# A change to a kernel

A Trainium2 kernel in Tile. Each change is traced through the code before it is run; then its result is given, and at the end why.

## The inputs

From the reference program:

~~~python
kernel_name = 'mk_conv_preact_d2_conv_nhwc96_29db72'
~~~

The reference program's inputs, by name, type and shape:

~~~text
x: float32 [1, 64, 64, 96]
L0_conv_in_proj_w: float32 [96, 384]
L0_conv_conv_w: float32 [192, 1, 3, 3]
L0_conv_conv_b: float32 [192]
L0_conv_x_proj_w: float32 [192, 38]
L0_conv_dt_proj_w: float32 [6, 192]
L0_conv_dt_proj_b: float32 [192]
L0_conv_A_log: float32 [192, 16]
L0_conv_D_skip: float32 [192]
L0_conv_out_proj_w: float32 [192, 96]
L0_conv_ln_g: float32 [192]
L0_conv_ln_b: float32 [192]
L1_conv_W_in: float32 [384, 96]
L1_conv_conv_w: float32 [192, 3]
L1_conv_conv_b: float32 [192]
L1_conv_W_x: float32 [38, 192]
L1_conv_W_dt: float32 [192, 6]
L1_conv_b_dt: float32 [192]
L1_conv_A_log: float32 [192, 16]
L1_conv_D: float32 [192]
L1_conv_W_out: float32 [96, 192]
~~~

## The kernel

This version passes the check below. Parts that the changes do not touch are left out, as marked.

~~~python
import itertools
from contextlib import ExitStack
import numpy as np
import concourse.bass as bass
import concourse.tile as tile
from concourse import mybir
from concourse._compat import with_exitstack
from concourse.masks import make_identity
F32 = mybir.dt.float32
BF16 = mybir.dt.bfloat16
AF = mybir.ActivationFunctionType
ALU = mybir.AluOpType
PSUM = bass.MemoryType.PSUM
DRAM = bass.MemoryType.DRAM
H = W = 64
L = H * W
C = 96
DI = 192
NS = 16
R = 6
E = R + 2 * NS
P = 128
HALF = DI - P
GRP = 3
NB = 512
NCH = L // NB
CH = 1024
NSC = L // CH
GN_EPS = 1e-5
LN_EPS = 1e-5
UNITS = ([(n,) for n in range(NS)], [(n, n + NS // 2) for n in range(NS // 2)])
A_COL = (0, NS)
UNIT = len(UNITS[0]) + len(UNITS[1])
CW = CH + NB
B_ROWS, DT_ROW, C_ROW = 96, 96, 96 + R
ROWS = C_ROW + NS
CB, DTB, DSK, LNG, LNB, ALOG = 0, 2, 4, 6, 8, 10
NVEC = ALOG + NS + NS // 2
# ... lines 39 to 41 left out
    at = (nodes + 1) / 2
# ... lines 43 to 49 left out
DIRS = 4
WT = 192
WIN = WCLASS[0][2]
# ... lines 53 to 56 left out
    at = (nodes + 1) / 2
# ... lines 58 to 64 left out
LOG1P_S, LOG1P_Q = _log1p_quadratics()
# ... lines 66 to 68 left out
    found, at = [], 0
# ... lines 70 to 75 left out
    part, (step, n) = ap.ap
    return bass.AP(ap.tensor, ap.offset + (n - 1) * step, [list(part), [-step, n]])
def group_norm_scale(nc, sb, ps, grp, stats, name):
    mv = sb.tile([C, 2], F32, name=f"mv_{name}")
    nc.vector.bn_aggr(mv, stats)
    mean, dev, rstd = (sb.tile([C, 1], F32, name=f"{x}_{name}") for x in ("mean", "dev", "rstd"))
    p0 = ps.tile([C, 1], F32, tag="gn", name=f"gn0_{name}")
    nc.tensor.matmul(p0, grp, mv[:, 0:1], start=True, stop=True)
    nc.vector.tensor_scalar(mean, p0, 1.0 / GRP, None, ALU.mult)
    nc.vector.tensor_sub(dev, mv[:, 0:1], mean)
    nc.vector.scalar_tensor_tensor(dev, dev, dev, mv[:, 1:2], ALU.mult, ALU.add)
    p1 = ps.tile([C, 1], F32, tag="gn", name=f"gn1_{name}")
    nc.tensor.matmul(p1, grp, dev, start=True, stop=True)
    nc.vector.tensor_scalar(rstd, p1, 1.0 / GRP, GN_EPS, ALU.mult, ALU.add)
    nc.scalar.activation(rstd, rstd, AF.Sqrt)
    nc.vector.reciprocal(rstd, rstd)
    return mean, rstd
# ... lines 93 to 98 left out
    lay = {}
    lay["w_z"] = sb.tile([C, 2, P], F32, name=f"wz_{name}")
    nc.sync.dma_start(lay["w_z"], w_z)
    lay["dt_w"] = sb.tile([R, 2, P], F32, name=f"dtw_{name}")
    nc.sync.dma_start(lay["dt_w"], dt_w)
    for key, src, n in (("w_x", w_x, E), ("w_out", w_out, C)):
        lay[key] = [
            sb.tile([P, n], F32, name=f"{key}0_{name}"),
            sb.tile([HALF, n], F32, name=f"{key}1_{name}"),
        ]
# ... lines 109 to 112 left out
    lay = {}
    lay["vec"] = sb.tile([P, NVEC], F32, name="vec_1")
    nc.sync.dma_start(lay["vec"], vec)
    lay["A"] = minus_exp(nc, sb, lay["vec"], "1")
    lay["w_z"] = sb.tile([C, 2, P], F32, name="wz_1")
    nc.sync.dma_start(lay["w_z"], w_z)
    lay["dt_w"] = sb.tile([DT_ROW + R, 2, P], F32, name="dtw_1")
# ... lines 120 to 124 left out
        for to, src in ((raw, w_x), (w_o, w_out)):
# ... lines 126 to 132 left out
        for copy in range(3):
# ... lines 134 to 145 left out
    cw = sb.tile([C, taps, 2 * P], F32, name=f"cw_{name}")
# ... lines 147 to 153 left out
        col = bass.ts(c, NB)
        for t in range(2):
            pc = ps.tile([P, NB], F32, tag="conv", bufs=3, name=f"pc_{name}_{c}_{t}")
# ... lines 157 to 164 left out
        pd = ps.tile([E, NB], F32, tag="dbl", bufs=2, name=f"pd_{name}_{c}")
# ... lines 166 to 168 left out
    bias = lay["vec"][:, DTB + t : DTB + t + 1]
# ... lines 170 to 176 left out
            pv = ps.tile([P, NB], F32, tag="pv", name=f"pv_{name}_{c}")
            nc.tensor.matmul(pv, lay["dt_w"][:, t, :], low, start=True, stop=True)
# ... lines 179 to 188 left out
    share = P // len(states)
# ... lines 190 to 197 left out
        b, cc, da = [], [], []
        for c in range(NSC):
            b.append(pools["B"].tile([P, CH], F32, tag="B", name=f"B_{tag}_{c}"))
            load_states(nc, b[c], dbl_dram, R, states, c)
            cc.append(pools["C"].tile([P, CH], F32, tag="C", name=f"C_{tag}_{c}"))
            load_states(nc, cc[c], dbl_dram, R + NS, states, c)
            da.append(pools["dA"].tile([P, CH], F32, tag="dA", name=f"dA_{tag}_{c}"))
# ... lines 205 to 251 left out
        stats = sb.tile([C, NCH, nc.vector.BN_STATS_DIM], F32, name=f"stats0{name}")
# ... lines 253 to 255 left out
                nc.tensor.transpose(pt[:, bass.ts(j, P)], xt[:, c * (NB // P) + j, :], k["ident"])
# ... lines 257 to 260 left out
        rows = NB // W
# ... lines 262 to 273 left out
    cw = sb.tile([C, taps, 2 * P], F32, name=f"cw_{name}")
# ... lines 275 to 282 left out
    def __init__(self, of, tc, last=None):
        self.of, self.tc, self.engine, self.last = of, tc, last is not None, last or {}
# ... lines 285 to 304 left out
class Layer0:
    def __init__(self, nc, tc, k, lay, x, w_in, conv_w, w_out, x1, stats, dram, flag):
        self.raw, self.tc, self.nc = nc, tc, Ordered(nc, tc)
        self.k, self.lay, self.x, self.x1, self.stats = k, lay, x, x1, stats
        self.w_in, self.conv_w, self.w_out, self.dram, self.flag = w_in, conv_w, w_out, dram, flag
# ... lines 310 to 316 left out
        rows = self.x.rearrange("(p c) d -> p c d", c=n)
# ... lines 318 to 324 left out
        self.cw = sb.tile([C, 9, 2 * P], F32, name="cw_0")
# ... lines 326 to 331 left out
        self.taps = sb.tile([P, 9], F32, name="taps_0")
# ... lines 333 to 336 left out
        for hf in range(2):
            nc.sync.dma_start(self.w_o[self.half(hf), 1, 0:C], self.w_out[P:DI])
    def front(self, sb, ps):
        nc, k, x1 = self.nc, self.k, self.x1
        n = L // P
        stats = sb.tile([C, NCH, nc.vector.BN_STATS_DIM], F32, name="stats0")
# ... lines 343 to 345 left out
                nc.tensor.transpose(pt[:, j, :], self.xt[:, b * (NB // P) + j, :], k["ident"])
# ... lines 347 to 351 left out
        mean, rstd = group_norm_scale(nc, sb, ps, k["grp"], stats, "0")
        shift = sb.tile([C, 1], F32, name="shift0")
# ... lines 354 to 361 left out
        rows = NB // W
# ... lines 363 to 370 left out
        nc, lay, side = self.nc, self.lay, WT // H
        n = (side + 2) * (W + 2)
        work = sb.tile([P, 2 * CW], F32, tag="wg_0", name="window_work")
        xw, acc = work[:, 0 : 4 * n], work[:, 4 * n : 4 * n + DIRS * WT]
        for cols in range(2):
# ... lines 376 to 411 left out
        for cols in range(2):
            pw = ps.tile([P, 2, side, H], F32, tag="conv", bufs=3, name=f"pw_{cols}")
# ... lines 414 to 431 left out
        for cols in range(2):
# ... lines 433 to 438 left out
        for back in range(2):
# ... lines 440 to 445 left out
        nc, rows, side = self.nc, NB // W, WT // H
        made = []
        def evict():
            to, of = made.pop(0)
            nc.scalar.activation(to, of, AF.Identity, bias=self.lay["vec"][:, CB : CB + 1])
            self.convolved += 1
        for c in range(NCH):
            lo, hi = side if c == 0 else 0, rows - side if c == NCH - 1 else rows
            pc = ps.tile([P, NB], F32, tag="conv", bufs=3, name=f"pc_{c}")
# ... lines 455 to 471 left out
        nc, rows = self.nc, NB // W
        n = (rows + 2) // 2 * (W + 2)
        def project(c):
            px = ps.tile([P, 2, NB], F32, tag="px", name=f"px_{c}")
            for i in range(2):
                for hf in range(2):
                    at = ((2 * c + hf) * rows + i * (rows + 2) // 2) * (W + 2)
                    nc.tensor.matmul(
                        px[self.half(hf), i, 0:n], self.wi[:, P : P + HALF],
                        free(self.pad, (1, n), at=at), start=True, stop=True,
                    )
            xz = sb.tile([P, rows + 2, W + 2], F32, tag="xz", bufs=2, name=f"xz_{c}")
            nc.scalar.copy(free(xz, (n, 2), (1, n)), free(px, (NB, 2), (1, n)))
            return xz
# ... lines 486 to 514 left out
        nc, d4, rows = self.nc, self.k["d4"], WT
# ... lines 516 to 525 left out
        nc, k, lay, uw = self.nc, self.k, self.lay, self.uw
# ... lines 527 to 541 left out
        e, dt, acc, cum = ([None, None] for _ in range(4))
        for t in range(2):
            pv = ps.tile([P, 2, NB], F32, tag="pv", name=f"pvw_{t}")
# ... lines 545 to 567 left out
        def load(key, t):
            flat[key, t] = sb.tile(
                [P, n_cols[t]], F32, name=f"w{key}_{t}"
            )
            share = P // (1 + t)
            for i in range(1 + t):
                nc.sync.dma_start(
                    flat[key, t][i * share : (i + 1) * share, :],
                    rows_dram["BC".index(key), i : i + 1, 0 : n_cols[t]].to_broadcast(
                        [share, n_cols[t]]
                    ),
                )
# ... lines 580 to 586 left out
        last = list(e)
        for i, (_, b) in enumerate(LOG1P_Q):
# ... lines 589 to 605 left out
        da, g = (
            [sb.tile([P, (2 * CW, n_cols[1])[t]], F32, name=f"w{n}_{t}") for t in range(2)]
            for n in ("da", "g")
        )
# ... lines 610 to 644 left out
            nc.vector.tensor_mul(gate, gate, flat["B", t])
# ... lines 646 to 650 left out
            nc.vector.tensor_mul(gate, h, flat["C", t])
# ... lines 652 to 671 left out
        y1 = ps.tile([P, 2, NB], F32, tag="pv", name="wy_1")
# ... lines 673 to 688 left out
        self.z_tiles = [sb.tile([P, 2 * CW], F32, tag=f"w{n}_0", name=f"sz_{n}") for n in ("da", "g")]
    def check(self, sb, ps):
        nc, k, lay = self.nc, self.k, self.lay
# ... lines 692 to 706 left out
        pf = ps.tile([1, P], F32, tag="rows", name="pflag")
        nc.tensor.transpose(pf, worst[1], k["ident"])
# ... lines 709 to 726 left out
    def add_window1(self, y):
        for d in range(DIRS):
# ... lines 729 to 736 left out
            for hf in range(2):
# ... lines 738 to 741 left out
                src = free(
# ... lines 743 to 746 left out
    def sz(self, c):
        return self.z_tiles[c // 2][:, c % 2 * CW : (c % 2 + 1) * CW]
    def project_z(self, c, ps):
        nc, rows, w_z = self.nc, NB // W, self.lay["w_z"]
        for part in range(3):
            pz = ps.tile([P, NB], F32, tag="conv", bufs=3, name=f"pz0_{c}_{part}")
            for hf in (part,) if part < 2 else range(2):
                at = (2 * c + hf) * rows
                xn = self.pad[:, 1 + at : 1 + at + rows, 1 : W + 1]
# ... lines 756 to 762 left out
    def mean_rows(self, tiles, name):
        nc, mones = self.nc, self.k["mones"][0]
        rows = self.rows.tile([P, NB], F32, tag="rows", name=name)
        for t in range(2):
            for b in range(4):
                hf = b % 2
                part, col = (slice(0, P), hf * NB) if t == 0 else (self.half(hf), CH)
# ... lines 770 to 774 left out
    def spread(self, rows, c, name):
        nc, sel = self.nc, self.sel
        bc = self.bc.tile([P, 3, NB], F32, tag="bc", name=name)
        for t in range(2):
            for hf in range(2):
                to, m = (bc[:, hf, :], P) if t == 0 else (bc[self.half(hf), 2, :], HALF)
# ... lines 781 to 784 left out
    def tile(self, shape, name, c, bufs=2):
        return self.sb.tile(shape, F32, tag=name, bufs=bufs, name=f"{name}0_{c}")
    def out(self, c):
        for hf in range(2):
            self.out_half(c, hf)
    def out_half(self, c, hf):
        nc, v = self.nc, self.v[:, c, :]
        cols = slice(c * CH + hf * NB, c * CH + (hf + 1) * NB)
        po = self.po.tile([P, NB], F32, tag="po", name=f"po0_{c}_{hf}")
# ... lines 794 to 796 left out
        half = self.half(hf)
# ... lines 798 to 805 left out
    def deviation(self, pair):
        rows = self.mean_rows([self.sq[2 * pair], self.sq[2 * pair + 1]], f"pq_{pair}")
        self.rstd[pair] = dev = self.tile([P, NB], "dev", pair)
        self.nc.scalar.activation(dev, rows, AF.Sqrt, bias=self.k["ln_eps"])
    def inverse(self, pair):
        self.nc.vector.reciprocal(self.rstd[pair], self.rstd[pair])
    def scale(self, c):
        nc, vec = self.nc, self.lay["vec"]
        bc = self.spread(self.rstd[c // 2], c, f"br_{c}")
        parts = slice(0, CH), slice(CH, CW)
        for t, col in enumerate(parts):
# ... lines 817 to 820 left out
        for t, col in enumerate(parts):
# ... lines 822 to 825 left out
    def norm_and_out(self):
        self.mean, self.sq, self.rstd = {}, {}, {}
        for pair in range(2):
            rows = self.mean_rows([self.v[:, 2 * pair + i, :] for i in range(2)], f"pm_{pair}")
            self.mean[pair] = self.tile([P, NB], "mean", pair)
            self.nc.scalar.copy(self.mean[pair], rows)
        for step, at in (
            (self.center, 0), (self.center, 1), (self.center, 2), (self.deviation, 0),
            (self.center, 3), (self.inverse, 0), (self.scale, 0), (self.scale, 1),
            (self.deviation, 1), (self.inverse, 1), (self.out, 0), (self.scale, 2), (self.out, 1),
            (self.scale, 3), (self.out, 2),
        ):
# ... lines 838 to 840 left out
    def run(self, load):
        nc, tc, side = self.nc, self.tc, WT // H
        with ExitStack() as st:
# ... lines 844 to 847 left out
            cw = ExitStack()
            win = st.enter_context(tc.tile_pool(name="win", bufs=1))
# ... lines 850 to 855 left out
            ) as ps:
                load = load(nc)
# ... lines 858 to 879 left out
            work = self.windows(win, ps)
# ... lines 881 to 887 left out
            pools = [
# ... lines 889 to 896 left out
def layer0_general(nc, tc, k, lay, x, w_in, conv_w, u, xT_dram, dram, keep):
    dbl_rows = dram.tile([E, L], F32, name="dbl_rows")
    dbl_cols = dram.tile([E, L], F32, name="dbl_cols")
    with tc.tile_pool(name="a", bufs=1) as sb, tc.tile_pool(name="ap", bufs=1, space=PSUM) as ps:
        pad, norm = layer0_front(nc, tc, sb, keep, k, x, xT_dram, "g")
        rows = NB // W
        dbl = sb.tile([E, L], F32, name="dbl0")
        conv_in(
            nc, lay, u, sb, ps, w_in, conv_w, 9,
            lambda c, k: pad[:, c * rows + k // 3 : (c + 1) * rows + k // 3, k % 3 : k % 3 + W],
            dbl, "0",
        )
        nc.sync.dma_start(dbl_rows, dbl)
        dblc = sb.tile([E, L], F32, name="dblc")
        nc.vector.tensor_copy(
            dblc.rearrange("p (w h) -> p w h", h=H), dbl.rearrange("p (h w) -> p w h", w=W)
        )
        nc.scalar.dma_start(dbl_cols, dblc)
    for t in range(2):
        with tc.tile_pool(name=f"seq{t}", bufs=5) as seq:
            def seq_tile(name):
                return seq.tile([P, L], F32, tag="seq", name=f"{name}_{t}")
            def cumulate(dt, name):
                cf, cb = seq_tile(f"cf{name}"), seq_tile(f"cb{name}")
                one = k["ones"][:, 0:1].to_broadcast([P, L])
                nc.vector.tensor_tensor_scan(cf, one, dt, 0.0, ALU.mult, ALU.add)
                nc.vector.tensor_tensor_scan(
                    reverse(cb), one, reverse(dt), 0.0, ALU.mult, ALU.add
# ... lines 925 to 931 left out
            with ExitStack() as st:
                pools = {
                    k: st.enter_context(tc.tile_pool(name=f"{k}_{t}", bufs=n))
                    for k, n in (("B", 4), ("C", 4), ("dA", 4), ("g", 1), ("h", 2))
# ... lines 936 to 938 left out
                scan_tile(nc, lay, t, dt, w, gates, dbl_rows, k["fold"], k["gate_bias"], y, pools, f"r{t}")
                dtc, wc = seq_tile("dtc"), seq_tile("wc")
                for to, of in ((dtc, dt), (wc, w)):
                    nc.scalar.copy(
                        to.rearrange("p (w h) -> p w h", h=H), of.rearrange("p (h w) -> p w h", w=W)
                    )
                for c in range(NCH):
                    col = bass.ts(c, NB)
                    nc.vector.scalar_tensor_tensor(
                        u[:, t, col], u[:, t, col], k["d4"][:, t : t + 1], y[:, col], ALU.mult, ALU.add
# ... lines 949 to 951 left out
                scan_tile(nc, lay, t, dtc, wc, gates, dbl_cols, k["fold"], k["gate_bias"], y, pools, f"c{t}")
                for c in range(NCH):
                    nw = NB // H
                    view = u[:, t, :].rearrange("p (h w) -> p w h", w=W)[:, bass.ts(c, nw), :]
                    nc.vector.tensor_add(
                        view, view, y[:, bass.ts(c, NB)].rearrange("p (w h) -> p w h", h=H)
                    )
    return norm
def layer0_out(nc, tc, k, lay, u, mean0, rstd0, xT_dram, x1, stats):
    with tc.tile_pool(name="e", bufs=2) as sb, tc.tile_pool(name="ep", bufs=2, space=PSUM) as ps:
        gsc = [lay["vec"][:, LNG + t : LNG + t + 1] for t in range(2)]
        bsc = [lay["vec"][:, LNB + t : LNB + t + 1] for t in range(2)]
        mones = k["mones"]
        for c in range(NCH):
            col = bass.ts(c, NB)
            pm = ps.tile([P, NB], F32, tag="pm", name=f"pm_{c}")
            over_inner(nc, pm, mones, u[:, 0, col], u[0:HALF, 1, col])
            sq = sb.tile([P, 2, NB], F32, tag="sq", name=f"sq_{c}")
            for t in range(2):
                nc.vector.tensor_sub(u[:, t, col], u[:, t, col], pm)
                nc.scalar.activation(sq[:, t, :], u[:, t, col], AF.Square)
            pq = ps.tile([P, NB], F32, tag="pq", name=f"pq_{c}")
            over_inner(nc, pq, mones, sq[:, 0, :], sq[0:HALF, 1, :])
            sd = sb.tile([P, NB], F32, tag="sd", name=f"sd_{c}")
            nc.scalar.activation(sd, pq, AF.Sqrt, bias=k["ln_eps"])
            nc.vector.reciprocal(sd, sd)
            for t in range(2):
                nc.vector.scalar_tensor_tensor(
                    u[:, t, col], u[:, t, col], gsc[t], sd, ALU.mult, ALU.mult
                )
        for c in range(NCH):
            col = bass.ts(c, NB)
            xc = sb.tile([C, NB], F32, tag="xc", name=f"xc_{c}")
            nc.sync.dma_start(xc, xT_dram[:, col])
            xn = sb.tile([C, NB], F32, tag="xn", name=f"xn_{c}")
            nc.vector.tensor_scalar(xn, xc, mean0, rstd0, ALU.subtract, ALU.mult)
            for t in range(2):
                pz = ps.tile([P, NB], F32, tag="pz", name=f"pz0_{c}_{t}")
                nc.tensor.matmul(pz, lay["w_z"][:, t, :], xn, start=True, stop=True)
                sz = sb.tile([P, NB], F32, tag="sz", name=f"sz0_{c}_{t}")
                nc.scalar.activation(sz, pz, AF.Silu)
                nc.vector.scalar_tensor_tensor(
                    u[:, t, col], u[:, t, col], bsc[t], sz, ALU.add, ALU.mult
                )
            po = ps.tile([C, NB], F32, tag="po", name=f"po0_{c}")
            over_inner(nc, po, lay["w_out"], u[:, 0, col], u[0:HALF, 1, col])
            nc.vector.tensor_add(x1[:, col], po, xc)
            nc.vector.bn_stats(stats[:, c, :], x1[:, col])
class Layer1:
    def __init__(self, nc, tc, st, k, lay, w_in, conv_w, x1, stats, c_dram, out, g):
        self.k, self.lay, self.x1, self.c_dram, self.out = k, lay, x1, c_dram, out
        self.g = g
# ... lines 1004 to 1161 stand in the diff
        self.at, of = s, self.units[s]
        of["C"] = self.tile("C", [P, CH], "C")
        c, i = divmod(s, UNIT)
# ... lines 1165 to 1189 stand in the diff
        )
    def keep_last(self, s):
        i = s % UNIT
        self.nc.scalar.copy(self.last[:, i : i + 1], self.units[s]["h"][:, CH - 1 : CH])
# ... lines 1194 to 1224 stand in the diff
        of, col = self.chunks[c], (slice(0, CH), slice(CH, CW))[t]
        self.at = c
        if t == 0:
# ... lines 1228 to 1292 stand in the diff
                self.spread(s + 1)
            if 0 < s <= n - UNIT:
                self.keep_last(s - 1)
            if s + 2 < n:
                self.decay(s + 2)
            if s < n:
                self.scan(s)
            if 1 <= s <= n:
                self.times_c(s - 1)
            if s >= 2:
# ... lines 1303 to 1313 stand in the diff
    with ExitStack() as st:
        Layer1(nc, tc, st, k, lay, w_in, conv_w, x1, stats, c_dram, out, g).run()
@with_exitstack
def tile_kernel(
    ctx: ExitStack, tc: tile.TileContext, x, w_in0, w_z0, cw0, w_x0, dt_w0, w_out0, vec0,
    w_in1, w_z1, cw1, w_x1, dt_w1, w_out1, vec1, out,
):
    nc = tc.nc
    const = ctx.enter_context(tc.tile_pool(name="const", bufs=1))
    dram = ctx.enter_context(tc.tile_pool(name="dram", bufs=1, space=DRAM))
    k = {}
    k["ident"] = ident = const.tile([P, P], F32, name="ident")
    make_identity(nc, ident)
    both = const.tile([P, P], F32, name="both")
    nc.vector.tensor_copy(both, ident)
    nc.vector.tensor_add(both[:, 0:HALF], both[:, 0:HALF], ident[:, HALF:P])
    nc.vector.tensor_copy(both[:, HALF:P], both[:, 0:HALF])
    k["fold"] = (ident, both)
    k["grp"] = grp = const.tile([C, C], F32, name="grp")
    nc.gpsimd.memset(grp, 1.0)
    for sign, base in ((1, 0), (-1, GRP - 1)):
        nc.gpsimd.affine_select(
            out=grp, in_=grp, compare_op=ALU.is_ge, fill=0.0, base=base,
            pattern=[[-GRP * sign, C // GRP], [0, GRP]], channel_multiplier=sign,
        )
    k["ones"] = const.tile([P, 1], F32, name="ones")
    nc.gpsimd.memset(k["ones"], 1.0)
    mones = const.tile([P, P], F32, name="mones")
    nc.gpsimd.memset(mones, 1.0 / DI)
    k["mones"] = (mones, mones[0:HALF, :])
    k["gate_bias"] = const.tile([P, 1], F32, name="gate_bias")
# ... lines 1345 to 1347 left out
    k["quad"] = const.tile([P, len(LOG1P_Q)], F32, name="quad")
    for i, (a, _) in enumerate(LOG1P_Q):
        nc.gpsimd.memset(k["quad"][:, i : i + 1], a)
# ... lines 1351 to 1355 left out
    def load(nc):
        lay0["vec"] = const.tile([P, NVEC], F32, name="vec_0")
        nc.sync.dma_start(lay0["vec"], vec0)
        yield
        lay0["A"] = minus_exp(nc, const, lay0["vec"], "0")
        nc.scalar.activation(k["root"], k["ones"][:, 0:1], AF.Sqrt)
        k["d4"] = const.tile([P, 2], F32, name="d4")
        nc.vector.tensor_scalar(k["d4"], lay0["vec"][:, DSK : DSK + 2], 4.0, None, ALU.mult)
        yield
        lay0.update(load_layer(nc, const, w_z0, w_x0, dt_w0, w_out0, "0"))
        yield
        lay1.update(load_layer1(nc, const, vec1, w_z1, w_x1, dt_w1, w_out1))
        k["pick"] = pick = const.tile([B_ROWS, NS + NS // 2, P], BF16, name="pick")
        for r in range(0, B_ROWS, 32):
            rows = slice(r, r + 32)
            for first, n, at, cols in (
                (0, NS, 0, slice(0, P)),
                (0, NS // 2, NS, slice(0, HALF)),
                (NS // 2, NS // 2, NS, slice(HALF, P)),
            ):
                width = cols.stop - cols.start
                nc.gpsimd.tensor_copy(
                    pick[rows, at : at + n, cols],
                    free(ident[rows, :], (1, n), (0, width), at=r + first),
                )
        yield
    xT_dram = dram.tile([C, L], F32, name="xT_dram")
    c_dram = dram.tile([NS, L], F32, name="c_dram")
    flag = const.tile([1, 1], mybir.dt.int32, name="flag")
    flag_dram = dram.tile([1, 1], mybir.dt.int32, name="flag_dram")
    def run(general):
        g = "g" if general else ""
        with tc.tile_pool(name=f"one{g}", bufs=1) as one:
            x1 = one.tile([C, L], F32, name=f"x1{g}")
            stats = one.tile([C, NCH, nc.vector.BN_STATS_DIM], F32, name=f"stats1{g}")
            if general:
                with tc.tile_pool(name="res", bufs=1) as res:
# ... lines 1393 to 1396 left out
                    layer0_out(nc, tc, k, lay0, u, *norm, xT_dram, x1, stats)
            else:
                Layer0(
                    nc, tc, k, lay0, x, w_in0, cw0, w_out0, x1, stats, dram, flag
                ).run(load)
                nc.sync.dma_start(flag_dram, flag)
            layer1(nc, tc, k, lay1, w_in1, cw1, x1, stats, c_dram, out, g)
# ... lines 1404 to 1413 left out
def kernel(**inputs):
# ... lines 1415 to 1446 left out
    args.append(nc.dram_tensor("out_0", (L, C), F32, kind="ExternalOutput").ap())
# ... lines 1448 to 1451 left out
~~~

## The check

Each version is built for the chip and then run in the instruction-level simulator with its race detector on. The run must end, and the outputs must be finite and agree with the reference within bounds. A version can fail by a data race, a semaphore race, a deadlock, NaN or inf, wrong values, a read of memory that it has not written, or a refusal by the build. The simulator fills memory that was never written with NaN and refuses most reads of bytes that still belong to an earlier tile. Tile gives a tile its slot at its first write; tiles of one tag take their slots in the order in which the code first writes them, while other ready work may be reordered; a deadlock over slots is found when the kernel is built. The race detector takes semaphore waits and drains, with what follows from them, as order. Queue order serves between TensorE's matmuls and transposes, except in the row-tile case below; on another engine it does not order a compute instruction's write after an earlier compute instruction's read, whatever the distance. It also counts as data races, when nothing orders them, two engines on one PSUM bank and 32-partition quadrant, reads included; two matmuls from different row tiles of one tiling mode into one bank and quadrant; and two Pool instructions in which different Q7 cores both read or both write the same 16 partitions, the cores being counted from each operand's start partition. A wait on an engine's compute instruction covers its earlier compute instructions. Most reads of SBUF or PSUM bytes last written under another tensor's name are refused, padding included.

## Change 1, to the kernel above

~~~diff
--- before.py
+++ after.py
@@ -1004,158 +1004,172 @@
         self.pools = {
             n: st.enter_context(tc.tile_pool(name=f"{n}_1{g}", bufs=b))
             for n, b in (
-                ("fix", 1), ("xn", 1), ("uz", 2), ("sp", 1), ("dt", 2), ("dup", 2), ("dbl", 1),
-                ("parts", 2), ("split", 1), ("C", 6), ("dA", 4), ("h", 3), ("v", 1), ("ob", 2),
+                ("fix", 1), ("xn", 2), ("uz", 2), ("sp", 1), ("dt", 2), ("dup", 2), ("dbl", 1),
+                ("parts", 2), ("split", 1), ("C", 6), ("dA", 4), ("h", 3), ("v", 1), ("oc", 1), ("ob", 2),
             )
         }
         fix = self.pools["fix"]
         cw = tap_weights(nc, fix, w_in, conv_w, 3, f"1{g}")
         self.cw = cw
         with tc.tile_pool(name=f"gn1{g}", bufs=1, space=PSUM) as ps:
-            mean, self.rstd = group_norm_scale(nc, fix, ps, k["grp"], stats, f"1{g}")
+            self.mean, self.rstd = group_norm_scale(nc, fix, ps, k["grp"], stats, f"1{g}")
         self.shift = fix.tile([C, 1], F32, name=f"shift1{g}")
         nc.vector.scalar_tensor_tensor(
-            self.shift, mean, -1.0, self.rstd, ALU.mult, ALU.mult
+            self.shift, self.mean, -1.0, self.rstd, ALU.mult, ALU.mult
         )
         self.diag = fix.tile([P, 2, P], F32, name=f"diag{g}")
         for t in range(2):
-            nc.vector.tensor_scalar(
+            nc.gpsimd.tensor_scalar(
                 self.diag[:, t, :], k["ident"], lay["vec"][:, DSK + t : DSK + t + 1], None, ALU.mult
             )
         self.last = fix.tile([P, UNIT], F32, name=f"last{g}")
-        for n, b, width in (("f", 2, CH), ("y0", 1, CH), ("y1", 1, NB), ("misc", 1, NB)):
+        for n, b in (("f", 2), ("y0", 1), ("y1", 1), ("misc", 1)):
             self.pools[n] = st.enter_context(
                 tc.tile_pool(name=f"{n}_1{g}", bufs=b, space=PSUM)
             )
         self.nc = Ordered(nc, tc)
-        self.warm = True
     def tile(self, pool, shape, name, dtype=F32):
         return self.pools[pool].tile(shape, dtype, tag=name, name=f"{name}{self.g}_{self.at}")
-    def misc(self, shape, name):
-        if self.warm:
-            shape = [shape[0], CH // NB, *shape[1:]]
-            at = self.pools["f"].tile(shape, F32, tag="f", name=f"{name}{self.g}_{self.at}")
-            return at[:, 0]
-        return self.pools["misc"].tile(shape, F32, tag="misc", name=f"{name}{self.g}_{self.at}")
+    def misc(self, c, shape, name):
+        return self.pools["misc"].tile(shape, F32, tag="misc", name=f"{name}{self.g}_{c}")
     def half1(self, hf):
         return slice(hf * HALF, (hf + 1) * HALF)
-    def both_tiles(self, c, name, taps, evict):
-        nc = self.nc
-        for hf in range(2):
-            self.at = c
-            ps = self.misc([P, NB], f"{name}0{hf}")
-            for j, (w, xn) in enumerate(taps):
-                nc.tensor.matmul(
-                    ps, w[:, 0:P], xn[:, hf * NB : hf * NB + NB],
+    def part(self, q):
+        return slice(q * NB, (q + 1) * NB)
+    def vec(self, col, q):
+        t = q // 2
+        return self.lay["vec"][:, col + t : col + t + 1]
+    def product(self, ps, q, taps):
+        for j, (w, xn) in enumerate(taps):
+            for hf in (q,) if q < 2 else range(2):
+                self.nc.tensor.matmul(
+                    ps if q < 2 else ps[self.half1(hf), :],
+                    w[:, 0:P] if q < 2 else w[:, P : P + HALF], xn[:, self.part(hf)],
                     start=(j == 0), stop=(j == len(taps) - 1),
                 )
-            evict(0, slice(hf * NB, hf * NB + NB), ps)
-            yield
-        self.at = c
-        ps = self.misc([P, NB], f"{name}1")
-        for j, (w, xn) in enumerate(taps):
-            for hf in range(2):
-                nc.tensor.matmul(
-                    ps[self.half1(hf), :], w[:, P : P + HALF], xn[:, hf * NB : hf * NB + NB],
-                    start=(j == 0), stop=(j == len(taps) - 1),
-                )
-        evict(1, slice(CH, CW), ps)
-        yield
-    def front_u(self, c, of):
-        nc, lay = self.nc, self.lay
+                yield
+    def conv_taps(self, xn):
+        return [(self.cw[:, j, :], xn[:, j : j + CH]) for j in range(3)]
+    def z_taps(self, xn):
+        return [(self.lay["w_z"].rearrange("c t p -> c (t p)"), xn[:, 2 : 2 + CH])]
+    def dt_taps(self, dbl):
+        rows = slice(DT_ROW, DT_ROW + R)
+        return [(self.lay["dt_w"][rows].rearrange("r t p -> r (t p)"), dbl[rows, :])]
+    def front_x(self, c):
+        nc, of = self.nc, self.chunks[c]
         self.at = c
         of["xn"] = xn = self.tile("xn", [C, CH + 2], "xn")
-        back = 2 if c else 0
-        if not c:
-            nc.gpsimd.memset(xn[:, 0:2], 0.0)
         nc.scalar.activation(
-            xn[:, 2 - back :], self.x1[:, c * CH - back : (c + 1) * CH], AF.Identity,
+            xn, self.x1[:, c * CH - 2 : (c + 1) * CH], AF.Identity,
             scale=self.rstd, bias=self.shift,
         )
         of["u"] = u = self.tile("uz", [P, CW], "u")
         yield
-        def with_bias(t, col, ps):
-            nc.scalar.activation(
-                u[:, col], ps, AF.Identity, bias=lay["vec"][:, CB + t : CB + t + 1]
-            )
-        yield from self.both_tiles(
-            c, "pc", [(self.cw[:, j, :], xn[:, j : j + CH]) for j in range(3)], with_bias
-        )
-    def front_z(self, c, of):
+        for q in range(3):
+            ps = self.misc(c, [P, NB], f"pc{q}")
+            yield from self.product(ps, q, self.conv_taps(xn))
+            nc.scalar.activation(u[:, self.part(q)], ps, AF.Identity, bias=self.vec(CB, q))
+    def front_z(self, c):
+        of = self.chunks[c]
         self.at = c
-        of["sz"] = sz = self.tile("uz", [P, CW], "sz")
-        w_z = self.lay["w_z"].rearrange("c t p -> c (t p)")
-        yield from self.both_tiles(
-            c, "pz", [(w_z, of["xn"][:, 2 : 2 + CH])],
-            lambda t, col, ps: self.nc.scalar.copy(sz[:, col], ps),
-        )
+        of["sz"] = self.tile("uz", [P, CW], "sz")
+        for q in range(3):
+            ps = self.misc(c, [P, NB], f"pz{q}")
+            yield from self.product(ps, q, self.z_taps(of["xn"]))
+            self.nc.scalar.copy(of["sz"][:, self.part(q)], ps)
     def silu(self, *tiles):
         for a in tiles:
             self.nc.scalar.activation(a, a, AF.Silu)
-    def front_dbl(self, c, of):
-        nc, lay, u = self.nc, self.lay, of["u"]
+    def project(self, c, hf, ps):
+        nc, w_x, u = self.nc, self.lay["w_x"], self.chunks[c]["u"]
+        half = self.half1(hf)
+        nc.tensor.matmul(ps, w_x[0], u[:, self.part(hf)], start=True, stop=False)
+        yield
+        nc.tensor.matmul(ps, w_x[1][half, :], u[half, CH:CW], start=False, stop=True)
+        yield
+    def write_c(self, c, hf):
+        col = slice(c * CH + hf * NB, c * CH + (hf + 1) * NB)
+        self.nc.sync.dma_start(
+            self.c_dram[:, col], self.chunks[c]["dbl"][C_ROW : C_ROW + NS, self.part(hf)]
+        )
+    def front_dbl(self, c):
+        of = self.chunks[c]
         self.at = c
         of["dbl"] = dbl = self.tile("dbl", [ROWS, CH], "dbl")
         for hf in range(2):
-            self.at = c
-            ps = self.misc([ROWS, NB], f"pd{hf}")
-            half = self.half1(hf)
-            nc.tensor.matmul(
-                ps, lay["w_x"][0], u[:, hf * NB : hf * NB + NB], start=True, stop=False
-            )
-            nc.tensor.matmul(ps, lay["w_x"][1][half, :], u[half, CH:CW], start=False, stop=True)
-            nc.scalar.copy(dbl[:, hf * NB : hf * NB + NB], ps)
-            if hf:
-                nc.sync.dma_start(self.c_dram[:, bass.ts(c, CH)], dbl[C_ROW : C_ROW + NS, :])
-            yield
-    def front_v(self, c, of):
-        nc, lay, dbl = self.nc, self.lay, of["dbl"]
+            ps = self.misc(c, [ROWS, NB], f"pd{hf}")
+            yield from self.project(c, hf, ps)
+            self.nc.scalar.copy(dbl[:, self.part(hf)], ps)
+            self.write_c(c, hf)
+    def front_v(self, c):
+        nc, of = self.nc, self.chunks[c]
         self.at = c
         of["e"], of["dt"] = e, dt = self.tile("sp", [P, CW], "e"), self.tile("dt", [P, CW], "dt")
-        def v_parts(t, col, ps):
-            bias = lay["vec"][:, DTB + t : DTB + t + 1]
-            nc.scalar.activation(e[:, col], ps, AF.Abs, bias=bias)
-            nc.scalar.activation(dt[:, col], ps, AF.Relu, bias=bias)
-        rows = slice(DT_ROW, DT_ROW + R)
-        yield from self.both_tiles(
-            c, "pv", [(lay["dt_w"][rows].rearrange("r t p -> r (t p)"), dbl[rows, :])], v_parts
-        )
-    def front_dt(self, c, of):
-        nc, e, dt = self.nc, of["e"], of["dt"]
-        nc.scalar.activation(e, e, AF.Exp, scale=-1.0)
+        for q in range(3):
+            ps = self.misc(c, [P, NB], f"pv{q}")
+            yield from self.product(ps, q, self.dt_taps(of["dbl"]))
+            nc.scalar.activation(e[:, self.part(q)], ps, AF.Abs, bias=self.vec(DTB, q))
+            nc.scalar.activation(dt[:, self.part(q)], ps, AF.Relu, bias=self.vec(DTB, q))
+    def front_dt(self, c, *cols):
+        nc, of = self.nc, self.chunks[c]
+        e, dt = of["e"], of["dt"]
         self.at = c
-        acc, last = self.tile("sp", [P, CW], "acc"), e
+        if "acc" not in of:
+            of["acc"], of["q"] = self.tile("sp", [P, CW], "acc"), self.tile("sp", [P, CW], "q")
+        acc, q = of["acc"], of["q"]
+        for col in cols:
+            nc.scalar.activation(e[:, col], e[:, col], AF.Exp, scale=-1.0)
+        last = e
         for i, (_, b) in enumerate(LOG1P_Q):
-            self.at = f"{c}_{i}"
-            q = self.tile("sp", [P, CW], "q")
-            nc.scalar.activation(q, e, AF.Square, bias=self.k["quad"][:, i : i + 1])
-            nc.vector.scalar_tensor_tensor(acc, q, b, last, ALU.add, ALU.mult)
+            for col in cols:
+                nc.scalar.activation(
+                    q[:, col], e[:, col], AF.Square, bias=self.k["quad"][:, i : i + 1]
+                )
+            yield
+            for col in cols:
+                nc.vector.scalar_tensor_tensor(
+                    acc[:, col], q[:, col], b, last[:, col], ALU.add, ALU.mult
+                )
             last = acc
-            yield
-        nc.vector.scalar_tensor_tensor(dt, acc, LOG1P_S, dt, ALU.mult, ALU.add)
+        yield
+        for col in cols:
+            nc.vector.scalar_tensor_tensor(
+                dt[:, col], acc[:, col], LOG1P_S, dt[:, col], ALU.mult, ALU.add
+            )
+    def front_w(self, c, *cols, engine):
+        of = self.chunks[c]
+        if "w" not in of:
+            self.at = c
+            of["w"] = self.tile("dt", [P, CW], "w")
+        for col in cols:
+            engine.tensor_mul(of["w"][:, col], of["dt"][:, col], of["u"][:, col])
+    def front_dup(self, c):
+        of = self.chunks[c]
         self.at = c
-        w = self.tile("dt", [P, CW], "w")
-        (nc.gpsimd if c else nc.vector).tensor_mul(w, dt, of["u"])
-        dt1, w1 = self.tile("dup", [P, CH], "dt1"), self.tile("dup", [P, CH], "w1")
-        for to, src in ((dt1, dt), (w1, w)):
+        of["dup"] = {}
+        for name in ("dt", "w"):
+            of["dup"][name] = to = self.tile("dup", [P, CH], f"{name}1")
             for share in range(2):
                 for hf in range(2):
-                    nc.sync.dma_start(
-                        to[self.half1(share), hf * NB : hf * NB + NB], src[self.half1(hf), CH:CW]
-                    )
-        of["dts"], of["w"] = (dt[:, 0:CH], dt1), (w[:, 0:CH], w1)
-        yield
-    def front_b(self, c, of):
-        nc, dbl = self.nc, of["dbl"]
+                    self.nc.sync.dma_start(
+                        to[self.half1(share), self.part(hf)], of[name][self.half1(hf), CH:CW]
+                    )
+    def of_unit(self, name, s):
+        c, i = divmod(s, UNIT)
+        of = self.chunks[c]
+        return of[name][:, 0:CH] if i < NS else of["dup"][name]
+    def front_b(self, c):
+        nc, dbl = self.nc, self.chunks[c]["dbl"]
         self.at = c
-        of["B"] = parts = self.tile("parts", [B_ROWS, CH], "parts", BF16)
+        self.chunks[c]["B"] = parts = self.tile("parts", [B_ROWS, CH], "parts", BF16)
         rest = self.tile("split", [B_ROWS, CH], "rest")
         mid = self.tile("split", [B_ROWS, CH], "mid", BF16)
         nc.scalar.copy(parts, dbl[0:B_ROWS, :])
         nc.gpsimd.tensor_sub(rest, dbl[0:B_ROWS, :], parts)
         yield
-        nc.scalar.copy(parts[32:64, :], rest[32:64, :])
-        nc.scalar.copy(mid[64:96, :], rest[64:96, :])
+        on = nc.scalar.copy if c else nc.gpsimd.tensor_copy
+        on(mid[64:96, :], rest[64:96, :])
+        on(parts[32:64, :], rest[32:64, :])
         nc.gpsimd.tensor_sub(parts[64:96, :], rest[64:96, :], mid[64:96, :])
         yield
     def load(self, s):
@@ -1165,25 +1179,24 @@
         load_states(self.nc, of["C"], self.c_dram, 0, (UNITS[0] + UNITS[1])[i], c)
     def decay(self, s):
         self.at = s
-        c, i = divmod(s, UNIT)
+        i = s % UNIT
         self.units[s]["dA"] = da = self.tile("dA", [P, CH], "dA")
         self.nc.scalar.activation(
-            da, self.chunks[c]["dts"][i // NS], AF.Exp, scale=self.lay["A"][:, i : i + 1]
+            da, self.of_unit("dt", s), AF.Exp, scale=self.lay["A"][:, i : i + 1]
         )
     def spread(self, s):
         self.at = s
         c, i = divmod(s, UNIT)
         self.units[s]["f"] = f = self.tile("f", [P, CH], "f")
         for hf in range(2):
-            col = bass.ts(hf, NB)
             self.nc.tensor.matmul(
-                f[:, col], self.k["pick"][:, i, :], self.chunks[c]["B"][:, col],
-                start=True, stop=True,
+                f[:, self.part(hf)], self.k["pick"][:, i, :],
+                self.chunks[c]["B"][:, self.part(hf)], start=True, stop=True,
             )
     def scan(self, s):
         self.at, of = s, self.units[s]
         c, i = divmod(s, UNIT)
-        self.nc.vector.tensor_mul(of["f"], of["f"], self.chunks[c]["w"][i // NS])
+        self.nc.vector.tensor_mul(of["f"], of["f"], self.of_unit("w", s))
         of["h"] = self.tile("h", [P, CH], "h")
         self.nc.vector.tensor_tensor_scan(
             of["h"], of["dA"], of["f"], self.last[:, i : i + 1] if c else 0.0, ALU.mult, ALU.add
@@ -1194,31 +1207,31 @@
     def times_c(self, s):
         of = self.units[s]
         self.nc.gpsimd.tensor_mul(of["C"], of["C"], of["h"])
+    def skip(self, c, q):
+        of, self.at = self.chunks[c], c
+        if q == 0:
+            of["y0"] = self.tile("y0", [P, CH], "y0")
+        if q == 2:
+            of["y1"] = self.tile("y1", [P, NB], "y1")
+        self.nc.tensor.matmul(
+            of["y1"] if q == 2 else of["y0"][:, self.part(q)], self.diag[:, q // 2, :],
+            of["u"][:, self.part(q)], start=True, stop=False,
+        )
     def fold(self, s):
         nc, k, terms = self.nc, self.k, self.units[s]["C"]
         c, i = divmod(s, UNIT)
-        of, self.at = self.chunks[c], c
-        if i == 0:
-            of["y0"] = self.tile("y0", [P, CH], "y0")
-        if i == NS:
-            of["y1"] = self.tile("y1", [P, NB], "y1")
-            nc.tensor.matmul(
-                of["y1"], self.diag[:, 1, :], of["u"][:, CH:CW], start=True, stop=False
-            )
+        of = self.chunks[c]
         for hf in range(2):
-            col = bass.ts(hf, NB)
             if i == 0:
-                nc.tensor.matmul(
-                    of["y0"][:, col], self.diag[:, 0, :], of["u"][:, col], start=True, stop=False
-                )
+                self.skip(c, hf)
             if i < NS:
                 nc.tensor.matmul(
-                    of["y0"][:, col], k["fold"][0], terms[:, col],
+                    of["y0"][:, self.part(hf)], k["fold"][0], terms[:, self.part(hf)],
                     start=False, stop=(i == NS - 1),
                 )
             else:
                 nc.tensor.matmul(
-                    of["y1"][self.half1(hf), :], k["fold"][1][:, 0:HALF], terms[:, col],
+                    of["y1"][self.half1(hf), :], k["fold"][1][:, 0:HALF], terms[:, self.part(hf)],
                     start=False, stop=(i == UNIT - 1),
                 )
     def gate(self, c, t):
@@ -1228,65 +1241,164 @@
             of["v"] = self.tile("v", [P, CW], "v")
         self.nc.vector.tensor_mul(of["v"][:, col], of[f"y{t}"], of["sz"][:, col])
     def back(self, c):
-        nc, k, lay, of = self.nc, self.k, self.lay, self.chunks[c]
-        self.gate(c, 1)
-        v = of["v"]
-        yield
+        nc, k, w_out, v = self.nc, self.k, self.lay["w_out"], self.chunks[c]["v"]
         for hf in range(2):
-            self.at = c
-            po = self.misc([P, NB // P, C], f"po{hf}")
+            self.at = f"{c}_{hf}"
+            half, cols = self.half1(hf), slice(c * CH + hf * NB, c * CH + (hf + 1) * NB)
+            po = self.misc(c, [C, NB], f"po{hf}")
+            products = (
+                (k["ident"][0:C, 0:C], self.x1[:, cols]), (w_out[0], v[:, self.part(hf)]),
+                (w_out[1][half, :], v[half, CH:CW]),
+            )
+            for i, (w, of) in enumerate(products):
+                nc.tensor.matmul(po, w, of, start=(i == 0), stop=(i == 2))
+                yield
+            oc = self.tile("oc", [C, NB], "oc")
+            nc.scalar.copy(oc, po)
+            pt = self.misc(c, [P, NB // P, C], f"pt{hf}")
+            for j in range(NB // P):
+                nc.tensor.transpose(pt[:, j, :], oc[:, j * P : (j + 1) * P], k["ident"][0:C, 0:C])
+            yield
+            ob = self.tile("ob", [P, NB // P, C], "ob")
+            nc.scalar.copy(ob, pt)
+            nc.sync.dma_start(self.out[cols].rearrange("(k p) d -> p k d", p=P), ob)
+    def start(self):
+        nc, of = self.nc, self.chunks[0]
+        self.at = 0
+        xn = of["xn"] = self.tile("xn", [C, CH + 2], "xn")
+        nc.gpsimd.memset(xn[:, 0:2], 0.0)
+        nc.vector.tensor_scalar(
+            xn[:, 2 : 2 + NB], self.x1[:, 0:NB], self.mean, self.rstd, ALU.subtract, ALU.mult
+        )
+        nc.scalar.activation(
+            xn[:, 2 + NB :], self.x1[:, NB:CH], AF.Identity, scale=self.rstd, bias=self.shift
+        )
+        u = of["u"] = self.tile("uz", [P, CW], "u")
+        dbl = of["dbl"] = self.tile("dbl", [ROWS, CH], "dbl")
+        e, dt = of["e"], of["dt"] = self.tile("sp", [P, CW], "e"), self.tile("dt", [P, CW], "dt")
+        def bank(pool, shape, name):
+            self.at = name
+            return self.tile(pool, shape, pool)
+        pc = bank("f", [P, 2, NB], "pc")
+        pd = bank("f", [ROWS, 2, NB], "pd")
+        pv = bank("y0", [P, 2, NB], "pv")
+        pc1, pv1 = self.misc(0, [P, NB], "pc1"), bank("y1", [P, NB], "pv1")
+        def conv0(hf):
+            for _ in self.product(pc[:, hf], hf, self.conv_taps(xn)):
+                pass
+            nc.scalar.activation(
+                u[:, self.part(hf)], pc[:, hf], AF.Silu, bias=self.vec(CB, hf)
+            )
+        def conv1(hf):
             half = self.half1(hf)
-            for j in range(NB // P):
-                at = hf * NB + j * P
-                for i, (lhsT, rhs) in enumerate((
-                    (v[:, at : at + P], lay["w_out"][0]),
-                    (v[half, CH + j * P : CH + (j + 1) * P], lay["w_out"][1][half, :]),
-                    (self.x1[:, c * CH + at : c * CH + at + P], k["ident"][0:C, 0:C]),
-                )):
-                    nc.tensor.matmul(po[:, j, :], lhsT, rhs, start=(i == 0), stop=(i == 2))
-            ob = self.tile("ob", [P, NB // P, C], "ob")
-            nc.scalar.copy(ob, po)
-            nc.sync.dma_start(
-                self.out[c * CH + hf * NB : c * CH + (hf + 1) * NB].rearrange(
-                    "(k p) d -> p k d", p=P
-                ),
-                ob,
-            )
+            for j, (w, x) in enumerate(self.conv_taps(xn)):
+                nc.tensor.matmul(
+                    pc1[half, :], w[:, P : P + HALF], x[:, self.part(hf)],
+                    start=(j == 0), stop=(j == 2),
+                )
+            nc.scalar.activation(
+                u[half, CH:CW], pc1[half, :], AF.Silu, bias=self.vec(CB, 2)[half, :]
+            )
+        def project(hf):
+            for _ in self.project(0, hf, pd[:, hf]):
+                pass
+            nc.vector.tensor_copy(dbl[:, self.part(hf)], pd[:, hf])
+            self.write_c(0, hf)
+        def v(q):
+            ps = pv[:, q] if q < 2 else pv1
+            for _ in self.product(ps, q, self.dt_taps(dbl)):
+                pass
+            nc.scalar.activation(e[:, self.part(q)], ps, AF.Abs, bias=self.vec(DTB, q))
+            nc.vector.tensor_scalar(
+                dt[:, self.part(q)], ps, self.vec(DTB, q), 0.0, ALU.add, ALU.max
+            )
+        conv0(0)
+        conv1(0)
+        conv0(1)
+        project(0)
+        conv1(1)
+        v(0)
+        project(1)
+        v(1)
+        for s in range(3):
+            self.load(s)
+        work = self.front_b(0)
+        next(work)
+        v(2)
+        pz = bank("f", [P, 2, NB], "pz")
+        for q in range(2):
+            for _ in self.product(pz[:, q], q, self.z_taps(xn)):
+                pass
+        pz1 = self.misc(0, [P, NB], "pz1")
+        for _ in self.product(pz1, 2, self.z_taps(xn)):
+            pass
+        for _ in work:
+            pass
+        tile0 = self.part(0), self.part(1)
+        for _ in self.front_dt(0, *tile0):
+            pass
+        self.front_w(0, *tile0, engine=nc.vector)
+        for s in range(2):
+            self.decay(s)
+        self.at = 0
+        sz = of["sz"] = self.tile("uz", [P, CW], "sz")
+        for q in range(3):
+            nc.scalar.copy(sz[:, self.part(q)], pz[:, q] if q < 2 else pz1)
+    def late(self):
+        tile1 = self.part(2)
+        yield from self.front_dt(0, tile1)
+        self.front_w(0, tile1, engine=self.nc.gpsimd)
+        yield
+        self.front_dup(0)
+        yield
+    def together(self, *works):
+        for _ in itertools.zip_longest(*works):
             yield
     def between(self, c):
-        yield from () if c + 1 == NSC else self.front_u(c + 1, self.chunks[c + 1])
+        of, more = self.chunks[c], c + 1 < NSC
+        if c == 0:
+            yield from self.together(self.late(), self.front_x(1))
+        elif more:
+            yield from self.conv
+        else:
+            yield
+            yield
+        self.silu(*((self.chunks[c + 1]["u"],) if more else ()), of["sz"])
         if c:
-            yield from self.back(c - 1)
-        if c + 1 < NSC:
-            after, this = self.chunks[c + 1], self.chunks[c]
-            yield from self.front_z(c + 1, after)
-            self.silu(after["u"], after["sz"], *(() if c else (this["sz"],)))
-            yield from self.front_dbl(c + 1, after)
-            yield from self.front_v(c + 1, after)
-            yield from self.front_dt(c + 1, after)
-            yield from self.front_b(c + 1, after)
+            self.gate(c - 1, 1)
+        if more:
+            yield from self.front_z(c + 1)
+            yield from self.front_dbl(c + 1)
+        self.skip(c, 2)
+        yield
+        back = self.back(c - 1) if c else ()
+        if more:
+            yield from self.together(self.front_v(c + 1), self.front_b(c + 1))
+            yield from self.together(self.front_softplus(c + 1), back)
+        else:
+            yield from back
+        if c + 2 < NSC:
+            self.conv = self.front_x(c + 2)
+            yield from itertools.islice(self.conv, 10)
+    def front_softplus(self, c):
+        yield from self.front_dt(c, slice(0, CW))
+        self.front_w(c, slice(0, CW), engine=self.nc.gpsimd)
+        yield
+        self.front_dup(c)
+        yield
     def run(self):
         n = NSC * UNIT
         self.chunks = [{} for _ in range(NSC)]
         self.units = [{} for _ in range(n)]
-        of = self.chunks[0]
-        for step in (self.front_u(0, of),):
-            for _ in step:
-                pass
-        self.silu(of["u"])
-        for step in (self.front_dbl, self.front_b, self.front_v, self.front_dt, self.front_z):
-            for _ in step(0, of):
-                pass
-        self.warm = False
-        for s in range(3):
-            self.load(s)
-        for s in range(2):
-            self.decay(s)
+        self.start()
         self.spread(0)
         for s in range(n + 2):
             c, i = divmod(s, UNIT)
-            if i == 0 and c < NSC:
-                work = self.between(c)
+            if c < NSC:
+                if i == 0:
+                    work = self.between(c)
+                for _ in range(2 if c == 0 or i % 2 else 1):
+                    next(work, None)
             if s + 3 < n:
                 self.load(s + 3)
             if s + 1 < n:
@@ -1303,11 +1415,10 @@
                 self.fold(s - 2)
             if i == NS + 2:
                 self.gate(c, 0)
-            if c < NSC and i >= (0 if c + 1 < NSC else 3):
-                next(work, None)
             if i == UNIT - 1:
                 for _ in work:
                     pass
+        self.gate(NSC - 1, 1)
         for _ in self.back(NSC - 1):
             pass
 def layer1(nc, tc, k, lay, w_in, conv_w, x1, stats, c_dram, out, g):
~~~

### Trace

1. Hunks in order.
 - Pools: `xn` goes to 2 bufs and `oc` is new. PSUM `f` 2, `y0`, `y1` and `misc` have 1 buf each.
 - `diag` moves to gpsimd, and `misc` takes the chunk and loses its warm form.
 - `both_tiles` becomes `product`, which yields after each matmul. `front_*` is cut into generators over `part(q)`, and `write_c` stores C by halves.
 - `front_dt` takes column lists. `front_w`, `front_dup` and `of_unit` replace the old tuples.
 - `front_b` copies move to gpsimd for chunk 0. `spread` and `scan` get renamed operands. `skip` is cut out of `fold`.
 - `back` computes [C, NB], copies it to `oc`, transposes and stores.
 - `start`, `late`, `together`, a new `between` and a new pace of `next(work)` in `run` are added. `gate(NSC - 1, 1)` comes before the last `back`.

2. PSUM banks. `f` is [P, 1024] fp32, 2 banks, with 2 bufs: 4. `y0` takes 2, `y1` 1 and `misc` 1. The sum is 8, which is all of PSUM. `pt` is 4·96·4 = 1536 bytes and fits one bank.

3. SBUF bytes per partition.
 - Layer 1 pools by tag: xn 8256, u and sz 24576, e, acc and q 18432, dt and w 24576, dt1 and w1 16384, dbl 4096, parts 4096, rest and mid 6144, C 24576, dA 16384, h 12288, v 6144, oc 2048, ob 3072. Sum: 171072.
 - `x1` and `stats` add 16576. The const tiles that can be named add about 16000, of which `pick` is 6144. `fix` adds about 4350.
 - The total is about 208000 against about 212,800. The remaining temporaries of `tap_weights` and `load_layer1` are in left-out lines, so the total cannot be finished. No refusal follows from the printed lines.

4. Operands in `start`. `nc.vector.tensor_scalar(... self.mean, self.rstd, ALU.subtract, ALU.mult)` has two fp32 [C, 1] scalars, one dtype. `nc.vector.tensor_copy(dbl..., pd)` and the add/max on `pv` each have one PSUM tensor input and write SBUF. The gpsimd `diag`, `front_b` and `front_w` operands are all SBUF. The Trainium skill bars GpSimd from PSUM, and none of these touches it.

5. Slots in `start`. `f` holds pc, pd, then pz in pc's slot after both conv activations. `spread(0)` takes pd's slot, whose reads end in `project(1)`. `spread(1)` takes pz's slot, read out by the `sz` copies at the end of `start`. `misc` holds pc1, then pz1 after `conv1(1)`. `y0` holds pv and `y1` holds pv1, both read by `v(0..2)` before any `skip`. Every earlier tile's last access precedes the next tile's first write.

6. Could a load read C rows before they are stored? The yields must be counted.
 - `front_x`: 1 + 3 + 3 + 6 = 13. `front_z` and `front_v` have one tap each: 1 + 1 + 2 = 4. `front_dbl`: 4. `front_b`: 2. `back`: 8. `front_softplus`: N + 3, with N = len(LOG1P_Q), not printed.
 - Chunk 0 makes 2 calls per trip. `write_c(1, 1)` runs at call 13 + 4 + 4 + 1 = 22, so i = 10, and the load of unit 24 is at i = 21.
 - For c = 1, 2 the calls run 1, 2, 1, 2: 34 by i = 22. `islice(self.conv, 10)` leaves 3 yields, so `write_c` completes at call 12. `dt` is final at call 18 + N, before the `decay` at i = 22 for any N up to 16.
 These readers follow their writers.

7. `misc` across chunks. The ten yields leave `pc2` after three of its six matmuls. The next `between` begins with `yield from self.conv`, so no other `misc` tile cuts in. In the `together` of softplus and `back`, only `back` uses `misc`. Within `back`, `po` is copied to `oc` before `pt`, and `pt` to `ob` before the next `po`. That order closes it.

8. `u` and `xn` reuse. `front_x(c + 2)` takes the slots of chunk c. `xn(c)` is last read in `front_z(c)`, and chunk 0's by the z products in `start`. `u(c)` is last read by `skip(c, 2)`, which `between(c)` runs before its tail. Both come before the new write.

9. `y1` has one slot. Does `gate(c - 1, 1)` come after the last fold of chunk c - 1, and does `skip(c, 2)` come after that gate? In `run` the `next(work)` calls stand above the fold of the same trip. UNIT = 16 + 8 = 24, and unit 24c - 1 is folded by `self.fold(s - 2)` at s = 24c + 1, i = 1.
 - c = 1: three yields remain in `self.conv`. Calls 1 (i = 0) and 2, 3 (i = 1) return them. Call 4, at i = 2, runs the silu and `gate(0, 1)`. Fold 23 was issued in trip i = 1, so it is in time.
 - c = 2: the same 3 yields, with the gate at i = 2 after fold 47.
 - c = 3: `more` is false, since NSC = 4096/1024 = 4. The branch is `yield`, `yield`, only two. Call 1 at i = 0 takes the first. At s = 73, i = 1, `range(2 if c == 0 or i % 2 else 1)` makes two calls. Call 2 takes the second, and call 3 runs `self.silu(of["sz"])`, `self.gate(2, 1)` and `self.skip(3, 2)`. Only afterwards does the same trip reach `self.fold(71)`, chunk 2's last unit with `stop=(i == UNIT - 1)`.

10. What follows from that order. `gate(2, 1)` reads chunk 2's `y1` without unit 71's product. Then `skip(3, 2)` does `of["y1"] = self.tile("y1", [P, NB], "y1")` and writes it as the first matmul of the new tile. The pool has `("y1", 1)`. The slot is free only when every access to the chunk 2 tile has ended, and `fold(71)` still writes that tile through `self.chunks[2]["y1"]`. `fold(71)` is a later TensorE instruction than `skip(3, 2)`.

11. Can the scheduler lift `fold(71)` over the skip? All of the work that `Layer1` issues in `run` goes through `self.nc = Ordered(nc, tc)`. Its body is left out, but its name and its `last` table per engine indicate that it chains each engine's instructions in code order. With that chain, the skip waits for the slot, the slot waits for `fold(71)`, and `fold(71)` waits for the skip on TensorE: a cycle, found at build. Without the chain the fold could go first, but the gate's earlier read would still lose unit 71. Either way the version does not survive.

12. The remaining places. `y0`: `gate(c, 0)` at i = 18 follows fold unit 15 at i = 17, and the next `skip(c + 1, 0)` comes at the next chunk's unit 0. The last `gate(3, 1)` follows the loop, after fold 95. `v(2)` is gated at part 0 (i = 18 of chunk 2), and `back(2)` reads it before `v(3)`, which is first written at i = 18 of chunk 3. `back(2)` starts at call 4, i = 2, and ends around i = 8.

13. Weighing. The one fault is the short last branch of `between`: two yields where chunks 1 and 2 have three, so the gate and the skip come one trip's fold too early. It holds on every run. With one `y1` slot and TensorE kept in code order, the cycle is met at build, before any value is computed. A failure at the gate's early read is the second choice, should the order not be enforced. The forecast is a deadlock over the `y1` slot.

Verdict before the run: it deadlocks (chance of passing: 4 in 100).

### Result

The version deadlocked.

~~~text
DeadlockException: Deadlock detected!
Tile y1_3_2571 (needed by I-2572, InstMatmult from kernel.py::294) is waiting for a slot of tag 'y1' of pool 'y1_1' (bufs=1); all of that tag's slots are held by y1_2_2230.
Tile C_77_2588 (needed by I-2589, InstDMACopy from kernel.py::294) is waiting for a slot of tag 'C' of pool 'C_1' (bufs=6); all of that tag's slots are held by C_71_2498, C_72_2513, C_73_2527, C_74_2541, C_75_2555, C_76_2573.
If the tiles on a line above must be live at the same time, raise bufs= for their tag or give some of them another tag.
  line 1559, in kernel: with tile.TileContext(nc) as tc:
~~~

## Trying a fix

Step 9 found this fault and step 10 its effect. `y1_3_2571`, first written by I-2572, is the tile of `skip(3, 2)`; the holder `y1_2_2230` still awaits `fold(71)`. `C_71` to `C_76` are held behind it, so `C_77` waits too. The last branch of `between` needs a third yield.

~~~diff
--- before.py
+++ after.py
@@ -1364,4 +1364,5 @@
             yield
             yield
+            yield
         self.silu(*((self.chunks[c + 1]["u"],) if more else ()), of["sz"])
         if c:
~~~

In chunk 3, calls 1 to 3 now end at i = 1 and `fold(71)` follows in that trip. Call 4, at i = 2, runs `gate(2, 1)` and `skip(3, 2)`. `back(2)` then takes calls 5 to 13, ending at i = 8, well before `v(3)` at i = 18. No tile or space is added. The risk left is a race or a wrong value that the build failure hid, chiefly in `start` and in the Pool copies of `front_b(0)`. Chance of passing: 80 in 100.

The patched version passed the check.

The run confirms that a third `yield` closes the deadlock and that nothing it hid fails the check; the patched version was not run on a chip. The patch cures the fault: call 4 issues `gate(2, 1)` and `skip(3, 2)` after `fold(71)`, so the gate reads the complete sum. It adds no order beyond that and keeps the change; it gives up only the place of the silu of `sz`, the gate, the skip and `back(2)` one call earlier in the last chunk. The branches for the other chunks need no mending.

## Why change 1 failed

The rule comes from the message and the code: a slot is released after its tile's last access, so a new tile of a one-slot tag must not be written ahead of the old tile's last access in an order that is kept. That `Ordered` keeps that order is likely; its body is not printed. Before the change, `fold` itself first wrote `y1`, at `i == NS`, long after the previous chunk's last fold, and in the last chunk `next(work, None)` stood below the fold and waited for i = 3.

On a chip. The build stops while the instructions are being ordered, so no program exists and nothing reaches a chip.

The trace in hindsight. The forecast was right. Steps 9 and 10 decided it. Step 11 rests on the unprinted body of `Ordered`; the result agrees with its chain.

Step 1 says too much of `front_b`: for chunk 0 two of its three copies move to gpsimd, and `nc.scalar.copy(parts, dbl[0:B_ROWS, :])` stays where it was. Step 6's call 22 for chunk 0 holds only if `len(LOG1P_Q)` is at most 10, since `together` runs on to the end of its longer generator; that length is not printed.

Step 3's open space total is settled for the patched version, which has the same pools and was built.

To carry over. When a generator paced by `next` takes over writing a one-slot accumulator, count its yields in every branch, the last chunk's included, and check that the previous tile's last fold and its gate are issued before the first write of the new tile.
